# A change to a kernel

A Trainium2 kernel in raw Bass. Each change is traced through the code before it is run; then its result is given, and at the end why.

## The inputs

From the reference program:

~~~python
kernel_name = 'mk_perceiver_d4_seqx_r8_4cad73'
~~~

The reference program's inputs, by name, type and shape:

~~~text
x: float32 [4, 128, 128]
ctx_1024: float32 [4, 2048, 128]
mask_SxS2_bk1: bool [128, 2048]
L0_xattn_Wq: float32 [128, 128]
L0_xattn_bq: float32 [128]
L0_xattn_Wk: float32 [128, 128]
L0_xattn_bk: float32 [128]
L0_xattn_Wv: float32 [128, 128]
L0_xattn_bv: float32 [128]
L0_xattn_Wo: float32 [128, 128]
L0_xattn_bo: float32 [128]
L0_attn_ln_g: float32 [128]
L0_attn_ln_b: float32 [128]
L0_attn_w1_w: float32 [128, 128]
L0_attn_w1_b: float32 [128]
L0_attn_v1_w: float32 [128, 128]
L0_attn_v1_b: float32 [128]
L0_attn_w2_w: float32 [128, 128]
L0_attn_w2_b: float32 [128]
L0_attn_conv_w: float32 [128, 1, 3]
L0_attn_A_log: float32 [128, 16]
L0_attn_D_skip: float32 [128]
L0_attn_W_dt: float32 [128, 128]
L0_attn_b_dt: float32 [128]
L0_attn_W_B: float32 [128, 16]
L0_attn_W_C: float32 [128, 16]
L0_ffn_Wg: float32 [128, 8]
L0_ffn_W1: float32 [8, 128, 512]
L0_ffn_b1: float32 [8, 512]
L0_ffn_W2: float32 [8, 512, 128]
L0_ffn_b2: float32 [8, 128]
L1_xattn_Wq: float32 [128, 128]
L1_xattn_Wk: float32 [128, 128]
L1_xattn_Wv: float32 [128, 128]
L1_xattn_wq_h: float32 [128, 8]
L1_xattn_bq_h: float32 [8]
L1_xattn_wk_h: float32 [128, 8]
L1_xattn_bk_h: float32 [8]
L1_xattn_wv_h: float32 [128, 8]
L1_xattn_bv_h: float32 [8]
L1_xattn_Wo: float32 [128, 128]
L1_attn_Wqkv: float32 [128, 384]
L1_attn_bqkv: float32 [384]
L1_attn_Wproj: float32 [128, 128]
L1_attn_bproj: float32 [128]
L1_ffn_W_base: float32 [128, 128]
L1_ffn_b_base: float32 [128]
L1_ffn_W_enc: float32 [8, 128, 32]
L1_ffn_b_enc: float32 [8, 32]
L1_ffn_W_dec: float32 [8, 32, 128]
L1_ffn_b_dec: float32 [8, 128]
L1_ffn_W_down: float32 [8, 128, 64]
L1_ffn_b_down: float32 [8, 64]
L1_ffn_W_up: float32 [8, 64, 128]
L1_ffn_b_up: float32 [8, 128]
L1_ffn_connected_idx: int32 [8]
L2_xattn_Wq: float32 [128, 128]
L2_xattn_bq: float32 [128]
L2_xattn_Wk: float32 [128, 128]
L2_xattn_bk: float32 [128]
L2_xattn_Wv: float32 [128, 128]
L2_xattn_bv: float32 [128]
L2_attn_W_in: float32 [128, 128]
L2_attn_b_in: float32 [128]
L2_attn_B_mat: float32 [128, 16]
L2_attn_C_mat: float32 [16, 128]
L2_attn_W_B: float32 [128, 128]
L2_attn_b_B: float32 [128]
L2_attn_W_D: float32 [128, 128]
L2_attn_b_D: float32 [128]
L2_attn_W_out: float32 [128, 128]
L2_attn_b_out: float32 [128]
L2_attn_W_ig: float32 [128, 16]
L2_attn_b_ig: float32 [16]
L2_attn_W_fg: float32 [128, 16]
L2_attn_b_fg: float32 [16]
L2_attn_gamma: float32 [128]
L2_attn_beta: float32 [128]
L2_ffn_gate_w: float32 [16, 128]
L2_ffn_w1: float32 [16, 128, 512]
L2_ffn_w2: float32 [16, 512, 128]
L3_xattn_g_norm: float32 [128]
L3_xattn_null_kv: float32 [2, 64]
L3_xattn_Wq: float32 [128, 1024]
L3_xattn_Wkv: float32 [128, 2048]
L3_xattn_q_scale: float32 [64]
L3_xattn_k_scale: float32 [64]
L3_xattn_Wout: float32 [1024, 128]
L3_xattn_g_out: float32 [128]
L3_attn_Wq: float32 [128, 128]
L3_attn_Wk: float32 [128, 128]
L3_attn_Wv: float32 [128, 128]
L3_attn_Wfc: float32 [128, 128]
L3_attn_bfc: float32 [128]
L3_attn_gamma: float32 [128]
L3_attn_beta: float32 [128]
L3_ffn_input_ids: int32 [2, 64]
L3_ffn_gate_w: float32 [16, 128]
L3_ffn_gate_b: float32 [16]
L3_ffn_w13: float32 [16, 128, 128]
L3_ffn_w2: float32 [16, 128, 64]
L3_ffn_w13_s: float32 [128, 128]
L3_ffn_w2_s: float32 [128, 64]
~~~

## The kernel

This version passes the check below. Parts that the changes do not touch are left out, as marked.

~~~python
from contextlib import ExitStack
import concourse.bass as bass
import concourse.mybir as mybir
import numpy as np
F32 = mybir.dt.float32
I32 = mybir.dt.int32
U8 = mybir.dt.uint8
ALU = mybir.AluOpType
ACT = mybir.ActivationFunctionType
AX = mybir.AxisListType
P = 128
B = 4
T = B * P
S = 2048
NK = B * S
H = 16
HD = P // H
DH = 64
# ... lines 19 to 29 left out
    def sends(self, signal):
        self.made[signal] = self.made.get(signal, 0) + 1
        return 1
    def sent(self, signal):
        return self.made[signal]
    def due(self, signal, n=1, lag=0):
        self.seen[signal] = self.seen.get(signal, 0) + n
        value = self.seen[signal] - lag
        if isinstance(value, int) and value <= 0:
            return None
        return value * 16 if signal.startswith("dma_") else value
# ... lines 41 to 60 left out
def build(nc, d, cols, rows):
    with ExitStack() as ctx:
# ... lines 63 to 65 left out
        def sem(name):
            if name not in made:
                made[name] = ctx.enter_context(nc.semaphore(name))
            return made[name]
# ... lines 70 to 90 left out
        WK = sb("WK", [P, H * DH])
# ... lines 92 to 96 left out
        PSUM = ctx.enter_context(nc.psum_tensor("PSUM", [P, 8, 512], F32))
        WC = CK[:, :, :].rearrange("p a b -> p (a b)")[:, 0:n_c]
        SPENT = WB[:, cols["l0a_w1"][1]:cols["l2f_WgT"][1]]
        SPARE = CK[:, :, :].rearrange("p a b -> p (a b)")[:, n_c:]
        def w(name, rows_=P):
            part, at, n = cols[name]
            return {"a": WA, "b": WB, "c": WC}[part][0:rows_, at:at + n]
# ... lines 104 to 106 left out
        def bank(k, rows_=P):
            return PSUM[0:rows_, k, :]
# ... lines 109 to 116 left out
        PE = Engine(nc.tensor)
        AC = Engine(nc.scalar)
        DV = Engine(nc.vector)
        PO = Engine(nc.gpsimd)
        mm, tp = nc.tensor.matmul, nc.tensor.transpose
        act, ve = nc.scalar.activation, nc.vector
# ... lines 123 to 181 left out
        SHALF = SM[:, 112:128].rearrange("p (b j) -> p b j", b=B)
        BUP = SM[:, 136:140]
        OHT = SM[:, 512:1024]
        def PICKT_(b):
            return OHT[0:NA, b * P:(b + 1) * P]
        XP, XB, BX, IG, FG, HR, YT, YV = (ARENA[:, k * 512:(k + 1) * 512] for k in range(8))
        QSC = ARENA[:, 0:4096].rearrange("p (c n) -> p c n", c=8)
        KG = ARENA[:, 4096:12288].rearrange("p (g c n) -> p g c n", g=2, c=8)
        PR = ARENA[:, 12288:16384].rearrange("p (k n) -> p k n", k=2)
        VT = ARENA[:, 16384:18432].rearrange("p (k n) -> p k n", k=2)
        QN = ARENA[:, 12288:16384].rearrange("p (b n) -> p b n", b=B)
        Q2 = ARENA[:, 16384:18432].rearrange("p (k n) -> p k n", k=2)
        LS = (SPARE[:, 0:2048], SPARE[:, 2048:4096])
        L9INV, OT8 = W8[:, 0:1024], W8[:, 1024:2048]
        PN = SPENT[:, 0:2048]
        KEEP_T = [KEYS[:, 0, :], KEYS[:, 1, :], W8[:, 512:1024], W8[:, 1024:1536]]
        KSQ = [W8[:, 1536:2048], HT[:, :], QT[:, :], OT[:, :], HN[:, :, :].rearrange("p b f -> p (b f)"),
               ACC[:, :, :].rearrange("p b f -> p (b f)")]
        NRM = TMP
        SCR, NKH, QSS = (SPENT[:, k:k + 64] for k in (4096, 4160, 4224))
        NSS, TOP, LOW, SHIFT, SCRC, NKC = (SPENT[:, k:k + 1] for k in range(4416, 4422))
        OAT = ACC
        GROUPS = NK // 512
        TILES = NK // P
        N8, SLOTS = 16, 16 * CAPACITY
        HALF = SLOTS // 2
        PAIRS8 = N8 // 2
        PW = 2 * FC * CAPACITY
        E8 = [ARENA[:, 14336 + e * NW:14336 + (e + 1) * NW] if e < 4 else
              ARENA[:, 4096 + (e - 4) * NW:4096 + (e - 3) * NW] if e < 14 else
              W8[:, (e - 14) * NW:(e - 13) * NW] for e in range(N8)]
        PLACED = SPARE[:, 0:B * SLOTS]
        PLACED_T = ARENA[0:CAPACITY, 0:4 * T].rearrange("p (k n) -> p k n", k=4)
        HID8 = SPARE[:, 2560:2560 + PAIRS8 * PW]
        XD = ARENA[:, 2048:2048 + SLOTS]
        OS = ARENA[0:CAPACITY, 2688:2688 + 4 * P].rearrange("p (k n) -> p k n", k=2)
        KT3 = KS[:, 0:512]
        V3 = ARENA[:, 0:512].rearrange("p (b f) -> p b f", b=B)
        HP = ARENA[:, 0:1024].rearrange("p (k n) -> p k n", k=2)
        TG = ARENA[:, 1024:2048].rearrange("p (k n) -> p k n", k=2)
        PAIRS = 9
        E11 = ARENA[:, 2048:2048 + PAIRS * 3 * P].rearrange("p (k n) -> p k n", k=PAIRS)
        PICK2 = ARENA[0:16, 2048 + PAIRS * 3 * P:2048 + PAIRS * 3 * P + 16 * DH]
        def key_plan(n0):
            plan, n, added = [], n0, n0 // 4
            for g in range(16):
                first, second = (3, 2) if g < 8 else (2, 2) if g < 14 else (0, 0)
                halves = list(range(added, n // 4))
                halves = halves[:2 - added % 2]
                turns = [h // 2 for h in (plan[-1][2] if plan else []) if h % 2]
                plan.append((list(range(n, n + first)), list(range(n + first, n + first + second)), halves, turns))
                added, n = added + len(halves), n + first + second
            assert added == n // 4 and not plan[-1][2]
            return plan
        work_v, work_o = {}, {}
        turns = [0]
        def turn_of(table, at):
            table[at] = turns[0] % 2
            turns[0] += 1
        OUT_AT = 7
        turn_of(work_v, 0)
        turn_of(work_v, 1)
        for t in range(TILES):
            if t > OUT_AT and t % KEY_TILES == OUT_AT:
                turn_of(work_o, t // KEY_TILES - 1)
            if t + 1 < TILES:
                turn_of(work_v, 2 * t + 2)
                turn_of(work_v, 2 * t + 3)
        work_o[B - 1] = 2
        block = ctx.enter_context(nc.Block())
        @block.sync
        def _(sync):
            def load(dst, src, signal):
                sync.dma_start(dst, src).then_inc(sem(signal), 16)
            load(X[:, :, :], d["x"], "dma_x")
            load(WA[:, :], d["wa"], "dma_wa")
            for c in range(B):
                load(CT[:, c * S:(c + 1) * S], d["ctxT"][:, c * S:(c + 1) * S], "dma_ctx%d" % c)
            load(WK[:, :], d["wk"], "dma_wk")
            nc.sync.wait_ge(sem("dma_ctx3"), SP.due("dma_ctx3"))
            load(ROWS[:, :], d["rows"].broadcast_to([P, d["rows"].shape[1]]), "dma_rows")
            load(WB[:, :], d["wb"], "dma_wb")
            load(MASK8[:, :], d["mask"], "dma_mask")
            load(IDX[:, :], d["idx"].broadcast_to([P, 8]), "dma_idx")
            load(CK[:, :, :].rearrange("p a b -> p (a b)"), d["l0f_experts"], "dma_experts")
            def keep_keys(n0):
                for n in range(n0, n0 + 64):
                    nc.sync.wait_ge(sem("keys_kept"), n + 1)
                    sync.dma_start(d["keys"][n // 8, :, (n % 8) * 512:(n % 8 + 1) * 512], KEEP_T[n % 4])\
                        .then_inc(sem("dma_keys%d" % (n % 4)), 16)
            keep_keys(0)
            nc.sync.wait_ge(sem("x_ready"), SP.due("x_ready", n=3))
            load(CK[:, :, :], d["ctxk"], "dma_ck")
            keep_keys(64)
            nc.sync.wait_ge(sem("x_ready"), SP.due("x_ready", n=2))
            load(W8[:, :], d["l2f_experts"][:, 14 * NW:16 * NW], "dma_moe8_early")
            load(ARENA[:, 14336:14336 + 4 * NW], d["l2f_experts"][:, 0:4 * NW], "dma_moe8_early")
            nc.sync.wait_ge(sem("x_ready"), SP.due("x_ready", n=2))
            load(ARENA[:, 4096:4096 + 4 * NW], d["l2f_experts"][:, 4 * NW:8 * NW], "dma_moe8")
            load(ARENA[:, 4096 + 4 * NW:4096 + 10 * NW], d["l2f_experts"][:, 8 * NW:14 * NW], "dma_moe8_late")
            load(WC, d["wc"], "dma_wc")
            nc.sync.wait_ge(sem("x_ready"), SP.due("x_ready", n=2))
            for k in range(4):
                nc.sync.wait_ge(sem("dma_keys%d" % k), 16 * 32)
            for g in range(GROUPS):
                if g >= 2:
                    nc.sync.wait_ge(sem("l3x_scores"), 8 * (g - 1))
                sync.dma_start(KG[:, g % 2, :, :].rearrange("p c n -> p (c n)"), d["keys"][g]).then_inc(sem("dma_keys_back%d" % (g % 2)), 16)
            nc.sync.wait_ge(sem("x_ready"), SP.due("x_ready"))
            load(ARENA[:, 2048:2048 + d["l3f_experts"].shape[1]], d["l3f_experts"], "dma_experts")
            sync.wait_ge(sem("x_ready"), 12)
            sync.dma_start(d["out"], X[:, :, :]).then_inc(sem("out_written"), 16)
            sync.wait_ge(sem("out_written"), 16)
        @block.gpsimd
        def _(gpsimd):
            def norm_pool():
                nc.gpsimd.wait_ge(sem("variance"), PO.due("variance"))
                nc.gpsimd.tensor_tensor(RSTD[:, :], VE[:, :], MHALF[:, :], ALU.pow).then_inc(sem("rstd"), PO.sends("rstd"))
            nc.gpsimd.memset(MHALF[:, :], -0.5).then_inc(sem("halves"), PO.sends("halves"))
            nc.gpsimd.wait_ge(sem("halves"), 1)
            norm_pool()
            def key_squares(n0):
                for n in range(n0, n0 + 64):
                    nc.gpsimd.wait_ge(sem("keys_kept"), n + 1)
                    if n >= 6:
                        nc.gpsimd.wait_ge(sem("key_squares_added"), (n - 6) // 4 + 1)
                    nc.gpsimd.tensor_tensor(KSQ[n % 6], KEEP_T[n % 4], KEEP_T[n % 4], ALU.mult)\
                        .then_inc(sem("key_squares"), PO.sends("key_squares"))
            key_squares(0)
            nc.gpsimd.wait_ge(sem("x_ready"), PO.due("x_ready"))
            nc.gpsimd.memset(CB[:, :, 0:P + 2:P + 1], 0.0).then_inc(sem("l0a_pads"), PO.sends("l0a_pads"))
            norm_pool()
            norm_pool()
            for half in range(2):
                nc.gpsimd.wait_ge(sem("l0a_decay"), PO.due("l0a_decay"))
                cut = DA.rearrange("p (n t) -> p n t", t=P)[:, :, 0:1]
                nc.gpsimd.memset(cut, 0.0).then_inc(sem("l0a_decay_cut"), PO.sends("l0a_decay_cut"))
# ... lines 319 to 331 left out
            for t in range(TILES - 1):
# ... lines 333 to 336 left out
                nc.gpsimd.tensor_tensor(LS[b % 2], LS[b % 2], PR[:, t % 2, :], ALU.add)\
# ... lines 338 to 344 left out
        def _(scalar):
# ... lines 346 to 426 left out
            for half in range(2):
                if half:
                    nc.scalar.wait_ge(sem("l0a_scan"), AC.due("l0a_scan"))
                for n in range(8):
                    last = act(DA[:, n * 512:(n + 1) * 512], DT, ACT.Exp, scale=ANEG[:, half * 8 + n:half * 8 + n + 1])
# ... lines 432 to 536 left out
            def probs(t, half):
                nc.scalar.wait_ge(sem("l3x_scores_taken"), AC.due("l3x_scores_taken", n=2))
                p = PR[:, t % 2, half * 1024:(half + 1) * 1024]
# ... lines 540 to 549 left out
            for t in range(TILES):
                if t and t % KEY_TILES == 0:
                    nc.scalar.wait_ge(sem("l3x_values"), t)
                    nc.scalar.wait_ge(sem("l3x_out_kept"), t // KEY_TILES - 1)
                    act(OT8, PSUM[:, 6:8, :].rearrange("p c n -> p (c n)"), ACT.Copy).then_inc(sem("l3x_o_kept"), AC.sends("l3x_o_kept"))
                if t + 1 < TILES:
# ... lines 556 to 558 left out
                if t and t % KEY_TILES == 0:
                    nc.scalar.wait_ge(sem("l3x_l"), t // KEY_TILES)
                    act(L9INV, PSUM[:, 0:2, :].rearrange("p c n -> p (c n)"), ACT.Copy).then_inc(sem("l3x_l_kept"), AC.sends("l3x_l_kept"))
            nc.scalar.wait_ge(sem("l3x_values"), TILES)
            nc.scalar.wait_ge(sem("l3x_out_kept"), B - 1)
            act(OT8, PSUM[:, 6:8, :].rearrange("p c n -> p (c n)"), ACT.Copy).then_inc(sem("l3x_o_kept"), AC.sends("l3x_o_kept"))
# ... lines 565 to 588 left out
        def _(vector):
# ... lines 590 to 592 left out
                last.then_inc(sem("dve_step"), DV.sends("dve_step"))
                nc.vector.wait_ge(sem("dve_step"), DV.sent("dve_step"))
                for b in range(B):
                    last = ve.bn_aggr(MV[:, b, :], ST[:, b, :])
                last.then_inc(sem("dve_step"), DV.sends("dve_step"))
                nc.vector.wait_ge(sem("dve_step"), DV.sent("dve_step"))
# ... lines 599 to 609 left out
                last.then_inc(sem("dve_step"), DV.sends("dve_step"))
                nc.vector.wait_ge(sem("dve_step"), DV.sent("dve_step"))
                for b in range(B):
                    last = ve.bn_aggr(MV[:, b, :], ST[:, b, :])
                last.then_inc(sem("dve_step"), DV.sends("dve_step"))
                nc.vector.wait_ge(sem("dve_step"), DV.sent("dve_step"))
                ve.tensor_scalar(VE[:, :], MV[:, :, 1], EPS, None, ALU.add).then_inc(sem("variance"), DV.sends("variance"))
                nc.vector.wait_ge(sem("rstd"), DV.due("rstd"))
                ve.tensor_copy(RFIRST[:, :], RSTD[:, :]).then_inc(sem("dve_step"), DV.sends("dve_step"))
                nc.vector.wait_ge(sem("dve_step"), DV.sent("dve_step"))
                ve.tensor_tensor(VE[:, :], MV[:, :, 1], RFIRST[:, :], ALU.mult).then_inc(sem("dve_step"), DV.sends("dve_step"))
                nc.vector.wait_ge(sem("dve_step"), DV.sent("dve_step"))
                ve.tensor_tensor(VE[:, :], VE[:, :], RFIRST[:, :], ALU.mult).then_inc(sem("dve_step"), DV.sends("dve_step"))
                nc.vector.wait_ge(sem("dve_step"), DV.sent("dve_step"))
                ve.tensor_scalar(VE[:, :], VE[:, :], EPS, None, ALU.add).then_inc(sem("variance"), DV.sends("variance"))
                nc.vector.wait_ge(sem("rstd"), DV.due("rstd"))
                ve.tensor_tensor(RFIRST[:, :], RFIRST[:, :], RSTD[:, :], ALU.mult).then_inc(sem("dve_step"), DV.sends("dve_step"))
                nc.vector.wait_ge(sem("dve_step"), DV.sent("dve_step"))
# ... lines 628 to 633 left out
                ve.tensor_tensor(X[:, :, :], X[:, :, :], over(bias_row, B), ALU.add).then_inc(sem("dve_step"), DV.sends("dve_step"))
                nc.vector.wait_ge(sem("dve_step"), DV.sent("dve_step"))
# ... lines 636 to 639 left out
            def core_dve(groups, causal=None):
# ... lines 641 to 650 left out
                        ve.tensor_tensor(sx, s, over(causal, 4), ALU.add).then_inc(sem("dve_step"), DV.sends("dve_step"))
                        nc.vector.wait_ge(sem("dve_step"), DV.sent("dve_step"))
                        ve.tensor_reduce(MX[:, g % 2, :], sx, AX.X, ALU.max).then_inc(sem("dve_step"), DV.sends("dve_step"))
                        nc.vector.wait_ge(sem("dve_step"), DV.sent("dve_step"))
# ... lines 655 to 657 left out
                        ve.tensor_reduce(MX[:, g % 2, :], s, AX.X, ALU.max).then_inc(sem("dve_step"), DV.sends("dve_step"))
                        nc.vector.wait_ge(sem("dve_step"), DV.sent("dve_step"))
# ... lines 660 to 672 left out
                ve.reciprocal(L_INV[:, 0:4 * groups], L_SUM[:, 0:4 * groups]).then_inc(sem("dve_step"), DV.sends("dve_step"))
                nc.vector.wait_ge(sem("dve_step"), DV.sent("dve_step"))
# ... lines 675 to 704 left out
                .then_inc(sem("dve_step"), DV.sends("dve_step"))
            nc.vector.wait_ge(sem("dve_step"), DV.sent("dve_step"))
            ve.scalar_tensor_tensor(out=conv, in0=CB[:, :, 1:P + 1], scalar=w("l0a_conv")[:, 1:2], in1=conv,
                                    op0=ALU.mult, op1=ALU.add).then_inc(sem("dve_step"), DV.sends("dve_step"))
            nc.vector.wait_ge(sem("dve_step"), DV.sent("dve_step"))
# ... lines 710 to 720 left out
                .then_inc(sem("dve_step"), DV.sends("dve_step"))
            nc.vector.wait_ge(sem("dve_step"), DV.sent("dve_step"))
# ... lines 723 to 726 left out
                .then_inc(sem("dve_step"), DV.sends("dve_step"))
            nc.vector.wait_ge(sem("dve_step"), DV.sent("dve_step"))
# ... lines 729 to 735 left out
            ve.tensor_tensor(DTU, DT, U, ALU.mult).then_inc(sem("dve_step"), DV.sends("dve_step"))
            nc.vector.wait_ge(sem("dve_step"), DV.sent("dve_step"))
            for half in range(2):
                for n in range(8):
                    nc.vector.wait_ge(sem("l0a_bc"), DV.due("l0a_bc"))
                    if half:
                        nc.vector.wait_ge(sem("l0a_added"), DV.due("l0a_added"))
                    ve.tensor_tensor(DBU[:, n * 512:(n + 1) * 512], bank(SPREAD_BANKS[(n + half * 16) % 6]), DTU, ALU.mult)\
# ... lines 744 to 748 left out
                for n in range(8):
                    nc.vector.wait_ge(sem("l0a_bc"), DV.due("l0a_bc"))
                    ve.tensor_tensor(DBU[:, n * 512:(n + 1) * 512], HS[:, n * 512:(n + 1) * 512],
                                     bank(SPREAD_BANKS[(n + 8 + half * 16) % 6]), ALU.mult)\
# ... lines 753 to 755 left out
                .then_inc(sem("dve_step"), DV.sends("dve_step"))
            nc.vector.wait_ge(sem("dve_step"), DV.sent("dve_step"))
# ... lines 758 to 763 left out
            ve.tensor_copy(LG[:, 0:32], PSUM[:, 5, 0:32]).then_inc(sem("dve_step"), DV.sends("dve_step"))
            nc.vector.wait_ge(sem("dve_step"), DV.sent("dve_step"))
# ... lines 766 to 769 left out
            last.then_inc(sem("dve_step"), DV.sends("dve_step"))
            nc.vector.wait_ge(sem("dve_step"), DV.sent("dve_step"))
# ... lines 772 to 775 left out
                .then_inc(sem("dve_step"), DV.sends("dve_step"))
            nc.vector.wait_ge(sem("dve_step"), DV.sent("dve_step"))
            nc.vector.wait_ge(sem("gate_exp"), DV.due("gate_exp"))
            ve.tensor_tensor(gx, gx, lg, ALU.mult).then_inc(sem("dve_step"), DV.sends("dve_step"))
            nc.vector.wait_ge(sem("dve_step"), DV.sent("dve_step"))
            ve.tensor_reduce(GS, gx, AX.X, ALU.add).then_inc(sem("dve_step"), DV.sends("dve_step"))
            nc.vector.wait_ge(sem("dve_step"), DV.sent("dve_step"))
            ve.reciprocal(GS, GS).then_inc(sem("dve_step"), DV.sends("dve_step"))
            nc.vector.wait_ge(sem("dve_step"), DV.sent("dve_step"))
# ... lines 785 to 787 left out
            ve.memset(EACC[:, :, :], 0.0).then_inc(sem("dve_step"), DV.sends("dve_step"))
            nc.vector.wait_ge(sem("dve_step"), DV.sent("dve_step"))
# ... lines 790 to 792 left out
                    ve.tensor_tensor(X[:, :, :], X[:, :, :], bank4(7), ALU.add).then_inc(sem("dve_step"), DV.sends("dve_step"))
                    nc.vector.wait_ge(sem("dve_step"), DV.sent("dve_step"))
# ... lines 795 to 804 left out
            ve.tensor_copy(NEG, MASK8[:, :]).then_inc(sem("dve_step"), DV.sends("dve_step"))
            nc.vector.wait_ge(sem("dve_step"), DV.sent("dve_step"))
            ve.tensor_scalar(KEEP, NEG, -1.0, 1.0, ALU.mult, ALU.add).then_inc(sem("dve_step"), DV.sends("dve_step"))
            nc.vector.wait_ge(sem("dve_step"), DV.sent("dve_step"))
            ve.tensor_scalar(NEG, NEG, MASKED, None, ALU.mult).then_inc(sem("dve_step"), DV.sends("dve_step"))
# ... lines 810 to 829 left out
            ve.reciprocal(LINV, LSUM).then_inc(sem("dve_step"), DV.sends("dve_step"))
# ... lines 831 to 933 left out
            ve.reciprocal(LINV, LSUM).then_inc(sem("dve_step"), DV.sends("dve_step"))
# ... lines 935 to 972 left out
            def block9_scales_dve():
# ... lines 974 to 993 left out
                nc.vector.wait_ge(sem("dve_step"), DV.sent("dve_step"))
                ve.tensor_reduce(NSS, NKH, AX.X, ALU.add).then_inc(sem("dve_step"), DV.sends("dve_step"))
                nc.vector.wait_ge(sem("dve_step"), DV.sent("dve_step"))
                ve.tensor_scalar(NSS, NSS, 1e-24, None, ALU.max).then_inc(sem("l3x_null_square"), DV.sends("l3x_null_square"))
                nc.vector.wait_ge(sem("l3x_null_square"), DV.sent("l3x_null_square"))
                nc.vector.wait_ge(sem("key_norms"), DV.due("key_norms"))
                ve.reciprocal(RK[:, :, :], RK[:, :, :]).then_inc(sem("dve_step"), DV.sends("dve_step"))
                nc.vector.wait_ge(sem("dve_step"), DV.sent("dve_step"))
                nc.vector.wait_ge(sem("l3x_null_rnorm"), DV.due("l3x_null_rnorm"))
                ve.tensor_scalar(NKC, w("l3x_nkc"), NSS, None, ALU.mult).then_inc(sem("dve_step"), DV.sends("dve_step"))
                nc.vector.wait_ge(sem("dve_step"), DV.sent("dve_step"))
                ve.tensor_copy(NKH[:, 0:32], NKC.broadcast_to([P, 32])).then_inc(sem("l3x_null_key"), DV.sends("l3x_null_key"))
                nc.vector.wait_ge(sem("l3x_null_key"), DV.sent("l3x_null_key"))
            norm_dve(X)
            nc.vector.wait_ge(sem("logits"), DV.due("logits"))
            lp = PSUM[:, 5, 0:B * 16].rearrange("p (b e) -> p b e", b=B)
            lg = LG.rearrange("p (b e) -> p b e", b=B)
            gx = GX.rearrange("p (b e) -> p b e", b=B)
            ve.tensor_reduce(GS, lp, AX.X, ALU.max).then_inc(sem("dve_step"), DV.sends("dve_step"))
            nc.vector.wait_ge(sem("dve_step"), DV.sent("dve_step"))
            ve.tensor_tensor(lg, lp, each(GS, 16), ALU.is_equal).then_inc(sem("l2f_onehot"), DV.sends("l2f_onehot"))
            nc.vector.wait_ge(sem("l2f_onehot"), DV.sent("l2f_onehot"))
            ve.tensor_tensor(gx, lp, each(GS, 16), ALU.subtract).then_inc(sem("gate_shifted"), DV.sends("gate_shifted"))
            nc.vector.wait_ge(sem("gate_shifted"), DV.sent("gate_shifted"))
            nc.vector.wait_ge(sem("l2f_places"), DV.due("l2f_places"))
            ve.tensor_tensor(GATE, PSUM[:, 6, 0:B * 16], LG, ALU.mult).then_inc(sem("dve_step"), DV.sends("dve_step"))
            nc.vector.wait_ge(sem("dve_step"), DV.sent("dve_step"))
            slots = row("iota")[:, 1:CAPACITY + 1]
            ve.tensor_tensor(PLACED.rearrange("p (a c) -> p a c", c=CAPACITY), each(GATE, CAPACITY),
                             over(slots, B * 16), ALU.is_equal)\
                .then_inc(sem("l2f_onehot"), DV.sends("l2f_onehot"))
            nc.vector.wait_ge(sem("l2f_onehot"), DV.sent("l2f_onehot"))
            nc.vector.wait_ge(sem("gate_exp"), DV.due("gate_exp"))
            ve.tensor_reduce(GS, gx, AX.X, ALU.add).then_inc(sem("dve_step"), DV.sends("dve_step"))
            nc.vector.wait_ge(sem("dve_step"), DV.sent("dve_step"))
            ve.reciprocal(GS, GS).then_inc(sem("dve_step"), DV.sends("dve_step"))
            nc.vector.wait_ge(sem("dve_step"), DV.sent("dve_step"))
            block9_scales_dve()
            nc.vector.wait_ge(sem("l2f_part_kept"), DV.due("l2f_part_kept", n=2))
            for g in range(PAIRS8):
                due = DV.due("l2f_combined", lag=2)
                if due is not None:
                    nc.vector.wait_ge(sem("l2f_combined"), due)
                for i in range(2):
                    nc.vector.wait_ge(sem("l2f_turned"), DV.due("l2f_turned"))
                    ve.tensor_copy(PLACED_T[:, 2 * (g % 2) + i, :], bank(1 + i, CAPACITY))\
                        .then_inc(sem("l2f_turned_kept"), DV.sends("l2f_turned_kept"))
            nc.vector.wait_ge(sem("l2f_combined"), DV.due("l2f_combined", n=0))
            for b in range(B):
                last = ve.scalar_tensor_tensor(out=X[:, b, :], in0=PSUM[:, 7, b * P:(b + 1) * P], scalar=GS[:, b:b + 1],
                                               in1=X[:, b, :], op0=ALU.mult, op1=ALU.add)
            last.then_inc(sem("x_ready"), DV.sends("x_ready"))
            nc.vector.wait_ge(sem("x_ready"), DV.sent("x_ready"))
            norm_twice_dve()
            q4 = QN.rearrange("p b (h e) -> p b h e", h=H)
            for b in range(B):
                nc.vector.wait_ge(sem("l3x_squares"), DV.due("l3x_squares"))
                ve.tensor_reduce(QSS[:, b * H:(b + 1) * H], Q2[:, b % 2, :].rearrange("p (h e) -> p h e", h=H),
                                 AX.X, ALU.add)\
                    .then_inc(sem("l3x_squares_summed"), DV.sends("l3x_squares_summed"))
            nc.vector.wait_ge(sem("l3x_squares_summed"), DV.sent("l3x_squares_summed"))
            ve.tensor_scalar(QSS, QSS, 1e-24, None, ALU.max).then_inc(sem("l3x_squares_ready"), DV.sends("l3x_squares_ready"))
            nc.vector.wait_ge(sem("l3x_squares_ready"), DV.sent("l3x_squares_ready"))
            nc.vector.wait_ge(sem("l3x_norms"), DV.due("l3x_norms"))
            ve.reciprocal(QSS, QSS).then_inc(sem("dve_step"), DV.sends("dve_step"))
            nc.vector.wait_ge(sem("dve_step"), DV.sent("dve_step"))
# ... lines 1060 to 1066 stand in the diff
                    nc.vector.wait_ge(sem("l3x_scores"), 2 * t + q // 2 + 1)
                if q == 0:
                    if t >= 2:
                        nc.vector.wait_ge(sem("l3x_values"), t - 1)
                        nc.vector.wait_ge(sem("l3x_summed"), t - 1)
                r, i = q // 2, q % 2
                rk = RK[:, t // 4, :].rearrange("p (t j x) -> p t j x", t=4, j=4)[:, t % 4, :, 2 * r + i]
                ve.tensor_tensor(PR[:, k, q * 512:(q + 1) * 512].rearrange("p (j n) -> p j n", j=4),
                                 PSUM[:, 2 + q, :].rearrange("p (j n) -> p j n", j=4), each(rk, P), ALU.mult)\
                    .then_inc(sem("l3x_scores_taken"), DV.sends("l3x_scores_taken"))
            def value_rows(t):
                nc.vector.wait_ge(sem("l3x_value_rows"), 2 * t + 1)
                if t >= 2:
                    nc.vector.wait_ge(sem("l3x_values"), t - 1)
                ve.tensor_copy(VT[:, t % 2, 0:512], bank(work_v[2 * t]))\
                    .then_inc(sem("l3x_first_values_kept"), DV.sends("l3x_first_values_kept"))
            def begin_sums(b):
                if b >= 2:
                    nc.vector.wait_ge(sem("l3x_l"), b - 1)
                ve.tensor_scalar(LS[b % 2], PN, w("l3x_first")[:, b:b + 1], None, ALU.mult)\
                    .then_inc(sem("l3x_l_begun"), DV.sends("l3x_l_begun"))
            def invert_sums(b, k):
                if k == 0:
                    nc.vector.wait_ge(sem("l3x_l_kept"), b + 1)
                ve.reciprocal(L9INV[:, k * 256:(k + 1) * 256], L9INV[:, k * 256:(k + 1) * 256])\
                    .then_inc(sem("dve_step"), DV.sends("dve_step"))
            def scale_out(b):
                nc.vector.wait_ge(sem("dve_step"), DV.sent("dve_step"))
                nc.vector.wait_ge(sem("l3x_o_kept"), b + 1)
# ... lines 1096 to 1107 stand in the diff
                ve.tensor_copy(OAT[:, b, :], PSUM[:, work_o[b], 0:P]).then_inc(sem("l3x_out_kept"), DV.sends("l3x_out_kept"))
            value_rows(0)
            nc.vector.wait_ge(sem("l3x_null"), DV.due("l3x_null"))
            begin_sums(0)
            for q in range(4):
                scale(0, q)
            for t in range(TILES):
                more = t + 1 < TILES
                begins = more and (t + 1) % KEY_TILES == 0
                b, k = t // KEY_TILES - 1, t % KEY_TILES
                if more:
                    scale(t + 1, 0)
                    scale(t + 1, 1)
                if t > OUT_AT and t % KEY_TILES == OUT_AT:
                    finish_out(t // KEY_TILES - 1)
                if more:
                    value_rows(t + 1)
                    scale(t + 1, 2)
                    scale(t + 1, 3)
                if begins:
                    begin_sums((t + 1) // KEY_TILES)
                if b >= 0 and 1 <= k <= 4:
                    invert_sums(b, k - 1)
                if b >= 0 and k == 5:
                    scale_out(b)
            finish_last()
            finish_out(B - 1)
            nc.vector.wait_ge(sem("l3x_out_kept"), DV.sent("l3x_out_kept"))
            norm_dve(OAT, turned=False)
            ve.tensor_tensor(ACC[:, :, :], HN[:, :, :], over(row("l3x_go"), B), ALU.mult)\
                .then_inc(sem("dve_step"), DV.sends("dve_step"))
            nc.vector.wait_ge(sem("dve_step"), DV.sent("dve_step"))
            ve.tensor_tensor(X[:, :, :], X[:, :, :], ACC[:, :, :], ALU.add).then_inc(sem("x_ready"), DV.sends("x_ready"))
            nc.vector.wait_ge(sem("x_ready"), DV.sent("x_ready"))
            norm_dve(X)
            lift_dve(row("l3a_bfc"))
            nc.vector.wait_ge(sem("v_rows"), DV.due("v_rows"))
            ve.tensor_copy(V3, bank4(7)).then_inc(sem("v_kept"), DV.sends("v_kept"))
            nc.vector.wait_ge(sem("v_kept"), DV.sent("v_kept"))
            core_dve(1, w("causal"))
            nc.vector.wait_ge(sem("values_summed"), DV.due("values_summed"))
            ve.tensor_tensor(ACC[:, :, :], bank4(6), each(L_INV[:, 0:B], P), ALU.mult)\
                .then_inc(sem("dve_step"), DV.sends("dve_step"))
            nc.vector.wait_ge(sem("dve_step"), DV.sent("dve_step"))
            ve.tensor_tensor(ACC[:, :, :], ACC[:, :, :], V3, ALU.add).then_inc(sem("dve_step"), DV.sends("dve_step"))
            nc.vector.wait_ge(sem("dve_step"), DV.sent("dve_step"))
            norm_dve(ACC)
            tail_dve()
            norm_dve(X)
            nc.vector.wait_ge(sem("l3f_scores"), DV.due("l3f_scores"))
            lg = LG.rearrange("p (b e) -> p b e", b=B)
            gx = GX.rearrange("p (b e) -> p b e", b=B)
            ve.tensor_scalar(LG, LG, 0.5, 0.5, ALU.mult, ALU.add).then_inc(sem("dve_step"), DV.sends("dve_step"))
            nc.vector.wait_ge(sem("dve_step"), DV.sent("dve_step"))
            ve.tensor_tensor(gx, lg, over(row("l3f_gb"), B), ALU.add).then_inc(sem("dve_step"), DV.sends("dve_step"))
            nc.vector.wait_ge(sem("dve_step"), DV.sent("dve_step"))
            for b in range(B):
                last = ve.max(M8[:, b, :], gx[:, b, :])
            last.then_inc(sem("dve_step"), DV.sends("dve_step"))
            nc.vector.wait_ge(sem("dve_step"), DV.sent("dve_step"))
            ve.tensor_tensor(gx, gx, M8[:, :, 3:4].broadcast_to([P, B, 16]), ALU.is_ge)\
                .then_inc(sem("dve_step"), DV.sends("dve_step"))
            nc.vector.wait_ge(sem("dve_step"), DV.sent("dve_step"))
            ve.tensor_tensor(lg, lg, gx, ALU.mult).then_inc(sem("dve_step"), DV.sends("dve_step"))
            nc.vector.wait_ge(sem("dve_step"), DV.sent("dve_step"))
            ve.tensor_reduce(GS, lg, AX.X, ALU.add).then_inc(sem("dve_step"), DV.sends("dve_step"))
            nc.vector.wait_ge(sem("dve_step"), DV.sent("dve_step"))
            ve.reciprocal(GS, GS).then_inc(sem("dve_step"), DV.sends("dve_step"))
# ... lines 1176 to 1206 left out
        def _(tensor):
# ... lines 1208 to 1222 left out
            def add_squares(halves):
                for h in halves:
# ... lines 1225 to 1227 left out
                    for j in range(4):
                        last = mm(PSUM[32 * j:32 * j + 32, 0, :], w("l3x_pick")[:, 32 * (h % 2):32 * (h % 2) + 32],
                                  KSQ[(4 * h + j) % 6], start=h % 2 == 0, stop=h % 2 == 1, skip_group_check=True)
# ... lines 1231 to 1346 left out
            def add_state(half, n):
                nc.tensor.wait_ge(sem("l0a_bc_taken"), 16 * half + 8 + n + 1)
                mm(bank(1), ident, DBU[:, n * 512:(n + 1) * 512], start=half == 0 and n == 0,
                    stop=half == 1 and n == 7, skip_group_check=True)\
                    .then_inc(sem("l0a_added"), PE.sends("l0a_added"))
            for half in range(2):
                for k in range(22 * half, 16 * half + 14):
                    spread(k)
                for n in range(8):
                    add_state(half, n)
                    if 16 * half + 14 + n < 32:
                        spread(16 * half + 14 + n)
# ... lines 1359 to 1419 left out
            def pieces_pe(part):
                for j in range(H):
                    at = part * P + j * HD
# ... lines 1423 to 1474 left out
            mm(PSUM[:, 5, 0:32], w("ones"), SM[:, 0:32], start=True, stop=True).then_inc(sem("l1f_loss"), PE.sends("l1f_loss"))
            nc.tensor.wait_ge(sem("l1f_losses"), PE.due("l1f_losses"))
            for b in range(B):
                sl = slice(b * P, (b + 1) * P)
# ... lines 1479 to 1506 left out
            for b in range(B):
                sl = slice(b * P, (b + 1) * P)
# ... lines 1509 to 1515 left out
            for b in range(B):
                for c in range(b + 1):
                    last = mm(PSUM[:, 6, b * 16:(b + 1) * 16], w("upto") if c == b else w("ones"),
# ... lines 1519 to 1528 left out
                if due is not None:
                    nc.tensor.wait_ge(sem("hidden_kept"), due)
                for i in range(2):
                    e = 2 * g + i
                    for c in range(FC):
                        at = (i * FC + c) * CAPACITY
                        last = mm(PSUM[:, 3 + g % 2, at:at + CAPACITY], E8[e][:, c * P:(c + 1) * P],
                                  XD[:, e * CAPACITY:(e + 1) * CAPACITY], start=True, stop=True)
                last.then_inc(sem("hidden"), PE.sends("hidden"))
            def turn_placed(g):
                if g:
                    nc.tensor.wait_ge(sem("l2f_turned_kept"), 2 * g)
                for i in range(2):
                    for b in range(B):
                        at = b * SLOTS + (2 * g + i) * CAPACITY
                        last = tp(PSUM[0:CAPACITY, 1 + i, b * P:(b + 1) * P], PLACED[:, at:at + CAPACITY], ident)
                    last.then_inc(sem("l2f_turned"), PE.sends("l2f_turned"))
            def second(g):
                nc.tensor.wait_ge(sem("hidden_kept"), N2 * FC + g + 1)
                for i in range(2):
                    for c in range(FC):
                        h = g * PW + (i * FC + c) * CAPACITY
                        last = mm(PSUM[0:CAPACITY, 5 + g % 2, i * P:(i + 1) * P], HID8[:, h:h + CAPACITY],
                                  E8[2 * g + i][:, FF + c * P:FF + (c + 1) * P], start=c == 0, stop=c == FC - 1)
                last.then_inc(sem("l2f_part"), PE.sends("l2f_part"))
            def combine(g):
                nc.tensor.wait_ge(sem("l2f_turned_kept"), 2 * g + 2)
                nc.tensor.wait_ge(sem("l2f_part_kept"), 2 + g + 1)
                for i in range(2):
                    for b in range(B):
                        last = mm(PSUM[:, 7, b * P:(b + 1) * P], PLACED_T[:, 2 * (g % 2) + i, b * P:(b + 1) * P],
                                  OS[:, g % 2, i * P:(i + 1) * P], start=g == 0 and i == 0 and b == 0,
                                  stop=g == PAIRS8 - 1 and i == 1, skip_group_check=True)
                last.then_inc(sem("l2f_combined"), PE.sends("l2f_combined"))
            nc.tensor.wait_ge(sem("dma_moe8_early"), PE.due("dma_moe8_early", n=2))
            nc.tensor.wait_ge(sem("l2f_part_kept"), PE.due("l2f_part_kept"))
            first(0)
            nc.tensor.wait_ge(sem("l2f_part_kept"), PE.due("l2f_part_kept"))
            first(1)
            for g in range(PAIRS8):
                turn_placed(g)
                if g == 0:
                    nc.tensor.wait_ge(sem("dma_moe8"), PE.due("dma_moe8"))
                if g == 2:
                    nc.tensor.wait_ge(sem("dma_moe8_late"), PE.due("dma_moe8_late"))
                second(g)
                if g + 2 < PAIRS8:
                    first(g + 2)
                if g:
                    combine(g - 1)
            combine(PAIRS8 - 1)
            freed = [None, None]
            def take(k):
                if freed[k] is not None:
                    nc.tensor.wait_ge(sem(freed[k][0]), freed[k][1])
            def value_rows(t, half):
                k = work_v[2 * t + half]
                take(k)
                mm(bank(k), CT[:, t * P:(t + 1) * P], w("l3x_Wv")[:, half * 512:(half + 1) * 512], start=True, stop=True)\
                    .then_inc(sem("l3x_value_rows"), PE.sends("l3x_value_rows"))
                freed[k] = (("l3x_first_values_kept", "l3x_last_values_kept")[half], t + 1)
            nc.tensor.wait_ge(sem("dma_wc"), PE.due("dma_wc"))
            turn_pe()
            nc.tensor.wait_ge(sem("turned_kept"), PE.due("turned_kept"))
            for b in range(B):
                for c in range(2):
# ... lines 1595 to 1601 stand in the diff
            freed[0] = freed[1] = ("l3x_q_scaled", 1)
            value_rows(0, 0)
            value_rows(0, 1)
            nc.tensor.wait_ge(sem("l3x_q_scaled"), B)
            nc.tensor.wait_ge(sem("l3x_null_key"), PE.due("l3x_null_key"))
            for b in range(B):
                for q in range(4):
                    r = DH * (q % 2)
                    c0 = 4 * (q // 2)
                    last = mm(PSUM[32 * b:32 * b + 32, 2 + q, :], NKH[r:r + DH, 0:32], QSC[r:r + DH, c0:c0 + 4, b * P:(b + 1) * P],
                              start=True, stop=True)
            last.then_inc(sem("l3x_null_scores"), PE.sends("l3x_null_scores"))
            nc.tensor.wait_ge(sem("l3x_null"), PE.due("l3x_null"))
            def scores(t):
                b, g = t // KEY_TILES, t // 4
                if t % 4 == 0:
                    nc.tensor.wait_ge(sem("dma_keys_back%d" % (g % 2)), 16 * (g // 2 + 1))
                for half in range(2):
                    if t:
                        nc.tensor.wait_ge(sem("l3x_scores_taken"), 4 * (t - 1) + 2 * half + 2)
                    for j in range(4):
                        c = 4 * half + j
                        for i in range(2):
                            last = mm(PSUM[:, 2 + 2 * half + i, j * P:(j + 1) * P],
                                      KG[DH * i:DH * (i + 1), g % 2, c, (t % 4) * P:(t % 4 + 1) * P],
                                      QSC[DH * i:DH * (i + 1), c, b * P:(b + 1) * P], start=True, stop=True)
                    last.then_inc(sem("l3x_scores"), PE.sends("l3x_scores"))
            def null_values(b):
                if b:
                    nc.tensor.wait_ge(sem("l3x_o_kept"), b)
                for q in range(4):
                    i = q % 2
                    mm(PSUM[DH * i:DH * (i + 1), 6 + q // 2, :], w("l3x_nvr")[32 * b:32 * b + 1, :],
                       PN[32 * b:32 * b + 1, q * 512:(q + 1) * 512], start=True, stop=False, skip_group_check=True)
            def values(t):
                nc.tensor.wait_ge(sem("l3x_probs"), 2 * t + 2)
                nc.tensor.wait_ge(sem("l3x_first_values_kept"), t + 1)
                nc.tensor.wait_ge(sem("l3x_last_values_kept"), t + 1)
                for c in range(8):
                    for i in range(2):
                        at = ((c // 4) * 2 + i) * 512 + (c % 4) * P
                        last = mm(PSUM[DH * i:DH * (i + 1), 6 + c // 4, (c % 4) * P:(c % 4 + 1) * P],
                                  VT[:, t % 2, (2 * c + i) * DH:(2 * c + i + 1) * DH], PR[:, t % 2, at:at + P],
                                  start=False, stop=t % KEY_TILES == KEY_TILES - 1, skip_group_check=True)
                last.then_inc(sem("l3x_values"), PE.sends("l3x_values"))
            def finish_sums(b):
                end = b == B - 1
                nc.tensor.wait_ge(sem("l3x_summed"), KEY_TILES * (b + 1) - end)
                take(0)
# ... lines 1651 to 1676 stand in the diff
            scores(0)
            for t in range(TILES):
                more = t + 1 < TILES
                if more:
                    scores(t + 1)
                if t > OUT_AT and t % KEY_TILES == OUT_AT:
                    finish_out(t // KEY_TILES - 1)
                if more:
                    value_rows(t + 1, 0)
                    value_rows(t + 1, 1)
                if t and t % KEY_TILES == 0:
                    finish_sums(t // KEY_TILES - 1)
                if t % KEY_TILES == 0:
# ... lines 1690 to 1695 stand in the diff
            mm(bank(5), w("l3a_Wq"), HT[:, :], start=True, stop=True).then_inc(sem("l3a_qk"), PE.sends("l3a_qk"))
            mm(bank(6), w("l3a_Wk"), HT[:, :], start=True, stop=True).then_inc(sem("l3a_qk"), PE.sends("l3a_qk"))
            for b in range(B):
                last = mm(PSUM[:, 7, b * P:(b + 1) * P], hT(b), w("l3a_Wv"), start=True, stop=True)
            last.then_inc(sem("v_rows"), PE.sends("v_rows"))
            nc.tensor.wait_ge(sem("l3a_qk_kept"), PE.due("l3a_qk_kept", n=2))
            nc.tensor.wait_ge(sem("v_kept"), PE.due("v_kept"))
            core_pe(1, lambda g, j: QT[:, j * P:(j + 1) * P], lambda g, j: KT3[:, j * P:(j + 1) * P],
                    lambda g, j: V3[:, j, :], lambda g, j: PSUM[:, 6, j * P:(j + 1) * P])
            turn_pe()
            nc.tensor.wait_ge(sem("turned_kept"), PE.due("turned_kept"))
            tail_pe(w("l3a_Wfc"))
            turn_pe()
            nc.tensor.wait_ge(sem("turned_kept"), PE.due("turned_kept"))
            logits_pe(w("l3f_WgT"), 16)
            nc.tensor.wait_ge(sem("dma_experts"), PE.due("dma_experts"))
            def up(p):
                k = p % 2
                due = PE.due("l3f_h", lag=2)
                if due is not None:
                    nc.tensor.wait_ge(sem("l3f_h"), due)
                for c in range(2):
                    last = mm(bank(1 + 2 * k + c), E11[:, p, c * P:(c + 1) * P], HT[:, :], start=True, stop=True)
                last.then_inc(sem("l3f_up"), PE.sends("l3f_up"))
            def gate(p):
                if p < PAIRS - 1:
                    mm(bank(5 + p % 2), PICK2[:, p * P:(p + 1) * P], GT[0:16, :], start=True, stop=True)\
                        .then_inc(sem("l3f_gate"), PE.sends("l3f_gate"))
            def down(p):
                nc.tensor.wait_ge(sem("l3f_h"), p + 1)
                rows_ = P if p < PAIRS - 1 else DH
                for b in range(B):
                    last = mm(PSUM[:, 7, b * P:(b + 1) * P], HP[0:rows_, p % 2, b * P:(b + 1) * P],
                              E11[0:rows_, p, 2 * P:3 * P], start=p == 0 and b == 0, stop=p == PAIRS - 1, skip_group_check=True)
                last.then_inc(sem("l3f_down"), PE.sends("l3f_down"))
            up(0)
            up(1)
            nc.tensor.wait_ge(sem("gates_ready"), PE.due("gates_ready"))
            for b in range(B):
                last = tp(PSUM[0:16, 6, b * P:(b + 1) * P], GATE[:, b * 16:(b + 1) * 16], ident)
            last.then_inc(sem("gates_turned"), PE.sends("gates_turned"))
            nc.tensor.wait_ge(sem("gates_kept"), PE.due("gates_kept"))
            gate(0)
            gate(1)
            for p in range(PAIRS):
                down(p)
                if p + 2 < PAIRS:
                    up(p + 2)
                    gate(p + 2)
def pack(parts):
    where, out, at = {}, [], 0
    for name, a in parts:
        full = np.zeros((P, a.shape[1]), a.dtype)
        full[:a.shape[0]] = a
        where[name] = (at, a.shape[1])
        out.append(full)
        at += a.shape[1]
    return where, np.concatenate(out, axis=1)
def lay_out(i):
    c = lambda v: np.ascontiguousarray(v)
    col = lambda v: v.reshape(-1, 1)
    eye = np.eye(P, dtype=np.float32)
    k = np.arange(P)
    a = [("ident", eye), ("ones", np.ones((P, P), np.float32)),
         ("headmask", (k[:, None] // HD == np.arange(H)[None]).astype(np.float32)),
         ("l0x_WqT", i["L0_xattn_Wq"].T), ("l0x_WkT", i["L0_xattn_Wk"].T), ("l0x_WvT", i["L0_xattn_Wv"].T),
# ... lines 1762 to 1765 left out
    b = [("causal", np.where(k[:, None] >= k[None], 0.0, FAR).astype(np.float32)),
# ... lines 1767 to 1797 left out
         ("l3x_pick", np.stack([(k[:, None] // DH + 2 * r == np.arange(32)[None]) for r in range(2)], 1).reshape(P, 64).astype(np.float32)),
# ... lines 1799 to 1801 left out
    cc = [("l3x_Wq", i["L3_xattn_Wq"]),
          ("l3x_Wv", wkv[:, H * DH:]),
# ... lines 1804 to 1812 left out
    for part, parts in (("a", a), ("b", b), ("c", cc)):
        where, arrays["w" + part] = pack(parts)
        cols.update({n: (part, *v) for n, v in where.items()})
# ... lines 1816 to 1821 left out
    arrays["wk"] = c(wkv[:, :H * DH])
# ... lines 1823 to 1835 left out
    for p in range(9):
        for q in range(2):
# ... lines 1838 to 1840 left out
            pairs[p, :, q * DH:(q + 1) * DH] = w13e[:DH].T
            pairs[p, :, P + q * DH:P + (q + 1) * DH] = w13e[DH:].T
            pairs[p, q * DH:(q + 1) * DH, 2 * P:] = w2e.T
    pick = np.repeat(np.eye(P, 16, dtype=np.float32), DH, axis=1)
# ... lines 1845 to 1858 left out
~~~

## The check

Each version is built for the chip and then run in the instruction-level simulator with its race detector on. The run must end, and the outputs must be finite and agree with the reference within bounds. A version can fail by a data race, a semaphore race, a deadlock, NaN or inf, wrong values, a read of memory that it has not written, or a refusal by the build. The simulator fills memory that was never written with NaN and refuses most reads of bytes that still belong to an earlier tile.

## Change 1, to the kernel above

~~~diff
--- before.py
+++ after.py
@@ -1060,7 +1060,7 @@
             for b in range(B):
                 q = PSUM[:, 2 * b:2 * b + 2, :].rearrange("p c (h e) -> p (c h) e", e=DH)
                 ve.tensor_tensor(q4[:, b, :, :], q, each(QSS[:, b * H:(b + 1) * H], DH), ALU.mult)\
-                    .then_inc(sem("l3x_q_rows"), DV.sends("l3x_q_rows"))
+                    .then_inc(sem("l3x_inverted"), DV.sends("l3x_inverted"))
             def scale(t, q):
                 k = t % 2
                 if q % 2 == 0:
@@ -1096,12 +1096,14 @@
                 ve.tensor_tensor(OT8, OT8, L9INV, ALU.mult).then_inc(sem("l3x_o_ready"), DV.sends("l3x_o_ready"))
             def finish_last():
                 nc.vector.wait_ge(sem("l3x_l"), B)
+                for k in range(2):
+                    half = slice(k * 256, (k + 1) * 256)
+                    ve.reciprocal(L9INV[:, half], PSUM[:, 0, half]).then_inc(sem("l3x_inverted"), DV.sends("l3x_inverted"))
                 nc.vector.wait_ge(sem("l3x_o_kept"), B)
                 for k in range(2):
-                    half = slice(k * 512, (k + 1) * 512)
-                    ve.reciprocal(L9INV[:, half], bank(k)).then_inc(sem("dve_step"), DV.sends("dve_step"))
-                    nc.vector.wait_ge(sem("dve_step"), DV.sent("dve_step"))
-                    ve.tensor_tensor(OT8[:, half], OT8[:, half], L9INV[:, half], ALU.mult)\
+                    nc.vector.wait_ge(sem("l3x_l"), B + k + 1)
+                    part = OT8.rearrange("p (c n) -> p c n", c=2)[:, :, k * 256:(k + 1) * 256]
+                    ve.tensor_tensor(part, part, PSUM[:, 4:6, k * 256:(k + 1) * 256], ALU.mult)\
                         .then_inc(sem("l3x_o_ready"), DV.sends("l3x_o_ready"))
             def finish_out(b):
                 nc.vector.wait_ge(sem("l3x_out"), b + 1)
@@ -1595,7 +1597,7 @@
                     last = mm(bank(2 * b + c), hT(b), w("l3x_Wq")[:, c * 512:(c + 1) * 512], start=True, stop=True)
                 last.then_inc(sem("l3x_q"), PE.sends("l3x_q"))
             for b in range(B):
-                nc.tensor.wait_ge(sem("l3x_q_rows"), PE.due("l3x_q_rows"))
+                nc.tensor.wait_ge(sem("l3x_inverted"), PE.due("l3x_inverted"))
                 for c in range(8):
                     last = tp(PSUM[:, 2 * b + c // 4, (c % 4) * P:(c % 4 + 1) * P], QN[:, b, c * P:(c + 1) * P], ident)
                 last.then_inc(sem("l3x_q_turned"), PE.sends("l3x_q_turned"))
@@ -1651,26 +1653,40 @@
                 take(1)
                 for q in range(4):
                     i = q % 2
-                    last = mm(PSUM[DH * i:DH * (i + 1), q // 2, :], w("ones")[:, 0:DH], LS[b % 2][:, q * 512:(q + 1) * 512],
-                              start=True, stop=not end, skip_group_check=True)
+                    if end:
+                        mm(PSUM[32 * q:32 * q + 32, 0, :], w("ones")[:, 0:32], LS[b % 2][:, q * 512:(q + 1) * 512],
+                           start=True, stop=False, skip_group_check=True)
+                    else:
+                        last = mm(PSUM[DH * i:DH * (i + 1), q // 2, :], w("ones")[:, 0:DH], LS[b % 2][:, q * 512:(q + 1) * 512],
+                                  start=True, stop=True, skip_group_check=True)
                 if end:
                     for q in range(4):
-                        i = q % 2
-                        last = mm(PSUM[DH * i:DH * (i + 1), q // 2, :], w("ones")[:, 0:DH],
+                        last = mm(PSUM[32 * q:32 * q + 32, 0, :], w("ones")[:, 0:32],
                                   PR[:, (TILES - 1) % 2, q * 512:(q + 1) * 512], start=False, stop=True, skip_group_check=True)
                 last.then_inc(sem("l3x_l"), PE.sends("l3x_l"))
                 freed[0] = freed[1] = ("l3x_l_kept", b + 1)
+            def spread_last():
+                for k in range(2):
+                    nc.tensor.wait_ge(sem("l3x_inverted"), B + k + 1)
+                    if k == 0:
+                        nc.tensor.wait_ge(sem("l3x_scores_taken"), 4 * TILES)
+                    for q in range(4):
+                        i = q % 2
+                        last = mm(PSUM[DH * i:DH * (i + 1), 4 + q // 2, k * 256:(k + 1) * 256], w("ones")[32 * q:32 * q + 1, 0:DH],
+                                  L9INV[32 * q:32 * q + 1, k * 256:(k + 1) * 256], start=True, stop=True, skip_group_check=True)
+                    last.then_inc(sem("l3x_l"), PE.sends("l3x_l"))
             def finish_out(b):
                 k = work_o[b]
                 if b < B - 1:
                     take(k)
                 else:
                     nc.tensor.wait_ge(sem("l3x_scores_taken"), 4 * TILES)
-                for c in range(8):
-                    if c % 4 == 0:
-                        nc.tensor.wait_ge(sem("l3x_o_ready"), b + 1 + (b == B - 1 and c == 4))
+                for n in range(8):
+                    c = (0, 1, 4, 5, 2, 3, 6, 7)[n] if b == B - 1 else n
+                    if n % 4 == 0:
+                        nc.tensor.wait_ge(sem("l3x_o_ready"), b + 1 + (b == B - 1 and n == 4))
                     last = mm(PSUM[:, k, 0:P], OT8[:, c * P:(c + 1) * P], w("l3x_Wout")[:, c * P:(c + 1) * P],
-                              start=c == 0, stop=c == 7)
+                              start=n == 0, stop=n == 7)
                 last.then_inc(sem("l3x_out"), PE.sends("l3x_out"))
                 if b < B - 1:
                     freed[k] = ("l3x_out_kept", b + 1)
@@ -1690,6 +1706,7 @@
                     null_values(t // KEY_TILES)
                 values(t)
             finish_sums(B - 1)
+            spread_last()
             finish_out(B - 1)
             turn_pe()
             nc.tensor.wait_ge(sem("turned_kept"), PE.due("turned_kept"))
~~~

### Trace

1. The diff, hunk by hunk.
- Hunk 1: the DVE query scaling increments `l3x_inverted` instead of `l3x_q_rows`, four times.
- Hunk 2: `finish_last` takes two reciprocals of bank 0, 256 columns each, into `L9INV`. It then waits `l3x_o_kept`. Two multiplies of `OT8` follow, by `PSUM[:, 4:6, k * 256:(k + 1) * 256]`, each behind `l3x_l >= B + k + 1`.
- Hunk 3: the PE wait before the query transposes is renamed in step with hunk 1.
- Hunk 4: for the last batch `finish_sums` writes four 32-partition strips of bank 0. The new `spread_last` broadcasts rows of `L9INV` into banks 4 and 5 and increments `l3x_l`. `finish_out` takes its chunks in the order 0, 1, 4, 5, 2, 3, 6, 7 for the last batch.
- Hunk 5: the call of `spread_last` between `finish_sums(B - 1)` and `finish_out(B - 1)`.

2. Does the shared name `l3x_inverted` mix two producers? In the printed lines both are DVE. The scaling loop gives 1 to 4, and `finish_last` gives 5 and 6. The PE waits are `PE.due` values 1 to 4, then `B + k + 1` = 5 and 6. Values 5 and 6 can only follow the two reciprocals, so no wait can be met by a different increment. Lines that might still name `l3x_q_rows` are not printed, and no printed line does.

3. `l3x_l`: the PE alone increments it. `finish_sums(0..3)` gives 1 to 4; `spread_last` gives 5 and 6. `finish_last` first waits for B = 4, which the last `finish_sums` supplies. Is there a cycle? DVE needs 4 and then gives inverted 5 and 6; PE needs 5 and 6 and gives `l3x_l` 5 and 6; DVE then waits for those. The ACT copy behind `l3x_o_kept` = 4 needs `l3x_values` = 64, issued before `finish_sums(3)`, and `l3x_out_kept` = 3, reached at t = 55. There is no cycle.

4. `finish_sums(3)`: for q = 0..3, `PSUM[32 * q:32 * q + 32, 0, :]` takes 32 columns of ones, K = 128, N = 512. Each q is a different quadrant of bank 0. `start=True` clears bits by bank × quadrant, as the Trainium skill's PSUM page states, so the four open groups do not clear each other, and the later `start=False` pass adds the probabilities of tile 63. All 128 partitions are written, so the full-height reciprocal reads no unwritten byte. `take(0)` and `take(1)` guard the earlier contents. `values(63)` already waited for `l3x_probs`, covering the `PR` read.

5. `L9INV` write before the `l3x_o_kept` wait: its older reader is `scale_out(2)` at t = 53, whose multiply increments `l3x_o_ready`. PE's `finish_out(2)` at t = 55 waits for that, and `l3x_l` = 4 comes later from PE. The overwrite is ordered. The PE read of `L9INV[32 * q:32 * q + 1, k * 256:...]` follows inverted 5 or 6, each on the reciprocal that wrote that half.

6. Operand legality of the spread: `w("ones")[32 * q:32 * q + 1, 0:DH]` and the `L9INV` row start at partitions 0, 32, 64 and 96, K = 1, output on 64 partitions at 0 or 64, N = 256, inside one bank. The multiply has only one PSUM input, as required. Two TensorE row tiles in one bank: bank 4 takes q = 0 on partitions 0-63 and q = 1 on 64-127; bank 5 takes q = 2 and 3 likewise. For k = 1 each quadrant gets the same row tile as for k = 0. Different row tiles never meet in one bank × quadrant.

7. The values: `OT8` column block c belongs to q = 2 * (c // 4) + i. Bank 4 + q // 2, partitions DH * i, holds the inverse for that q, columns (c % 4) * 128. The view `OT8.rearrange("p (c n) -> p c n", c=2)[:, :, 0:256]` covers c = 0, 1, 4, 5, and the second covers 2, 3, 6, 7. `finish_out(3)` reads the first four after `l3x_o_ready` = 4 and the rest after 5. The arithmetic is right. It writes bank 2 after all 256 `l3x_scores_taken`.

8. Banks 4 and 5 on entry: `scale(63, 2)` and `scale(63, 3)` read them last, and k = 0 waits `l3x_scores_taken` = 4 * 64 = 256. That write is ordered.

9. Now the two passes of the spread against the two multiplies. PE, k = 0: waits inverted 5, writes columns 0:256 of banks 4 and 5, gives `l3x_l` = 5. PE, k = 1: waits inverted 6, writes columns 256:512 of the same banks. DVE, k = 0: waits `l3x_l` = 5, reads `PSUM[:, 4:6, 0:256]`.
 Does anything order the DVE read for k = 0 with the PE writes for k = 1? Inverted 6 comes from the second reciprocal, which is issued in `finish_last` before either multiply. PE therefore needs nothing from the first multiply. DVE's first multiply needs only `l3x_l` = 5, not 6. The next PE wait depending on a multiply is `l3x_o_ready` = 4 in `finish_out(3)`, after all of `spread_last`. So the read and the writes are unordered.

10. The columns are disjoint, but the bank is the unit. The PSUM page states that TensorE writing and VectorE reading one bank × quadrant at once raises `PSUM_COLLISION`, disjoint columns included, and the colliding read mostly returns wrong data. The k = 0 multiply covers all four quadrants of banks 4 and 5, and the k = 1 matmuls write all four quadrants of both.
 Could timing keep them apart? After `l3x_l` = 5, PE goes straight to k = 1 once the second 256-column reciprocal is done, and DVE goes straight to the multiply once `l3x_o_kept` = 4 holds. The ACT copy could start when `values(63)` ended, before eight 512-column matmuls and the spread, so it is likely finished. Both sides are then released by nearly the same event, and overlap is the likely schedule. The two accesses are unordered whatever the timing.

11. Does the printed code treat banks this way elsewhere? The replaced lines used `bank(k)` whole, after a single `l3x_l`, with no PE write to it alongside. For t >= 1 `scores` writes banks 2 + 2 * half + i only after `l3x_scores_taken` for that half. So the overlap in step 9 is new. The bank 0 reciprocals are clean, since `spread_last` writes only banks 4 and 5 and `finish_out(3)` bank 2.

12. Weighing: semaphore counts, shapes, layout and liveness close. The one fault is the k = 1 pass of `spread_last` writing banks 4 and 5 while DVE's first multiply may be reading the same banks. The only remaining doubt is whether the detector works by bank or by bytes. The forecast is a PSUM bank conflict reported as a data race, met at the first multiply in `finish_last`.

Verdict before the run: it fails with a data race (chance of passing: 20 in 100).

### Result

The version failed with a data race.

~~~text
PsumBankConflict: PSUM bank conflict (core 0): PE WRITE(PSUM) and the earlier DVE READ(PSUM) both use PSUM bank 4, partitions 0-31, and nothing orders them: the earlier instruction is DVE instruction #908 and engine PE is only synchronized with DVE instructions through #907.
Prior Instruction I-4561 : DVE TensorTensor wait:S[l3x_l]>=5 out=[dt.float32@W8_set+1024:[[2048, 128], [512, 2], [1, 256]]] in=[dt.float32@W8_set+1024:[[2048, 128], [512, 2], [1, 256]], dt.float32@PSUM_set+2048:[[4096, 128], [512, 2], [1, 256]]] op=AluOpType.mult  update:S[l3x_o_ready]++1
Current Instruction I-10199 :  PE Matmult wait:S[l3x_inverted]>=6 out=[dt.float32@PSUM_set+2304:[[4096, 64], [1, 256]]] in=[dt.float32@W8_set+256:[[2048, 1], [1, 256]], dt.float32@WA_set+128:[[787, 1], [1, 64]]] start_tensor_calc=True stop_tensor_calc=True tile_size=(32, 64) tile_position=(0, 0) 
~~~

## Trying a fix

Step 9 found this fault and step 10 its bank rule: DVE #908 is the k = 0 multiply behind `l3x_l` >= 5, and the PE write is k = 1 behind `l3x_inverted` >= 6, which covers DVE only through #907, the second reciprocal. Banks 0 and 1 are free by then, so moving k = 1 there keeps the pipelining.

~~~diff
--- before.py
+++ after.py
@@ -1104,5 +1104,5 @@
                     nc.vector.wait_ge(sem("l3x_l"), B + k + 1)
                     part = OT8.rearrange("p (c n) -> p c n", c=2)[:, :, k * 256:(k + 1) * 256]
-                    ve.tensor_tensor(part, part, PSUM[:, 4:6, k * 256:(k + 1) * 256], ALU.mult)\
+                    ve.tensor_tensor(part, part, PSUM[:, 4 - 4 * k:6 - 4 * k, k * 256:(k + 1) * 256], ALU.mult)\
                         .then_inc(sem("l3x_o_ready"), DV.sends("l3x_o_ready"))
             def finish_out(b):
@@ -1673,5 +1673,5 @@
                     for q in range(4):
                         i = q % 2
-                        last = mm(PSUM[DH * i:DH * (i + 1), 4 + q // 2, k * 256:(k + 1) * 256], w("ones")[32 * q:32 * q + 1, 0:DH],
+                        last = mm(PSUM[DH * i:DH * (i + 1), 4 - 4 * k + q // 2, k * 256:(k + 1) * 256], w("ones")[32 * q:32 * q + 1, 0:DH],
                                   L9INV[32 * q:32 * q + 1, k * 256:(k + 1) * 256], start=True, stop=True, skip_group_check=True)
                     last.then_inc(sem("l3x_l"), PE.sends("l3x_l"))
~~~

The first multiply keeps banks 4 and 5 while the second spread writes banks 0 and 1. `l3x_inverted` = 6 follows both bank 0 reads, and `take(0)` and `take(1)` already cleared older reads of both banks. The second multiply uses the same shifted slice, and no semaphore count changes. `finish_out(3)` writes bank 2 only. The remaining risk is a left-out user of bank 0 or 1, or a later fault that the stop hid; a pass is likely. Chance of passing: 91 in 100.

The patched version passed the check.

The pass confirms that the second spread and the first multiply can stay unordered once their banks differ; on a chip the patched version was not run. The patch cures the fault, adds no wait and gives up no overlap or part of the change. Its two edits shift the write and the read together, and neither was run alone. No other printed place needs mending.

## Why change 1 failed

The Trainium skill's PSUM page decides the case: engines touching one bank × quadrant together collide, even at disjoint columns. Before the change, `l3x_l` reached B only after PE's last write to banks 0 and 1, and `finish_out(3)` wrote bank 2, so no PE write could meet the reads. A chip would be harmed if the accesses overlap: error 1004 and mostly wrong reads (not run).

The trace in hindsight. The forecast was right. Step 9 decided it: `l3x_inverted` 6 depends on the second reciprocal, not on the first multiply. Step 10 supplied the bank × quadrant rule. Recounted: four increments from the scaling loop and two from the reciprocals make 6; `l3x_l` ends at 6; `l3x_o_ready` goes from 3 to 5; `l3x_scores_taken` reaches 256. The patched version leaves these counts alone. The doubt in step 12, bank or bytes, is settled by the message: bank. Step 10's likely overlap in time was a guess, which the results do not settle.

To carry over. When a broadcast into PSUM is cut into two passes pipelined against a VectorE reader, check that the second pass's wait covers the read of the first, or that the write and the read share no bank × quadrant, since disjoint columns within one still collide. Check too that an output started after the first part avoids every bank × quadrant still being read, or waits for that read.
